# Start-up load order: when the second half of the input, the head constants and the third modulation block are fetched, and where the modulation columns are formed

A Trainium2 kernel in raw Bass, reviewed for correctness before it was run.

## The reference

~~~python
import numpy as np
import jax
import jax.numpy as jnp
def _softmax(x, axis=-1):
    return jax.nn.softmax(x, axis=axis)
def _gelu(x):
    return jax.nn.gelu(x, approximate=True)
def _silu(x):
    return jax.nn.silu(x)
def _sigmoid(x):
    return jax.nn.sigmoid(x)
def _layernorm(x, axis=-1, eps=1e-05):
    m = jnp.mean(x, axis=axis, keepdims=True)
    v = jnp.var(x, axis=axis, keepdims=True)
    return (x - m) / jnp.sqrt(v + eps)
def _scatter_add(tgt, idx, src, axis=0):
    return tgt.at[idx].add(src)
def _segment_sum(src, seg, n):
    return jax.ops.segment_sum(src, seg, n)
kernel_name = 'mk_adaln_d1_jaxref_r8_2e1a45'
def setup_inputs(seed: int=0):
    np.random.seed(seed)
    _w = jnp.asarray
    def _L0_attn_setup():
        import jax, jax.numpy as jnp
        import numpy as np
        import math
        NH, NKV, D = (32, 8, 128)
        def _alibi_slopes(n):
            cp2 = 2 ** math.floor(math.log2(n))
            base = 2.0 ** (-8.0 / cp2)
            slopes = base ** np.arange(1, cp2 + 1, dtype=np.float32)
            if cp2 != n:
                extra_base = 2.0 ** (-4.0 / cp2)
                extra = extra_base ** np.arange(1, 1 + 2 * (n - cp2), 2, dtype=np.float32)
                slopes = np.concatenate([slopes, extra])
            return slopes.astype(np.float32)
        key = jax.random.key(seed)
        k1, k2, k3 = jax.random.split(key, 3)
        B, S, H = (4, 128, 512)
        qkv_out = NH * D + 2 * NKV * D
        return {'hidden_states': jax.random.normal(k1, (B, S, H), jnp.float32) * 0.02, 'w_qkv': jax.random.normal(k2, (H, qkv_out), jnp.float32) * 0.02, 'w_o': jax.random.normal(k3, (NH * D, H), jnp.float32) * 0.02}
    _L0_attn_in = _L0_attn_setup()
    def _L0_ffn_setup():
        import jax, jax.numpy as jnp
        import numpy as np
        HIDDEN = 512
        INTER = 1376
        GROUPSIZE = 128
        PACK = 8
        def dequant_gptq(qweight, scales, zeros, groupsize):
            K = qweight.shape[0] * PACK
            N = qweight.shape[1]
            k = jnp.arange(K)
            q = qweight[k // PACK, :] >> (k % PACK * 4)[:, None] & 15
            n = jnp.arange(N)
            z = zeros[:, n // PACK] >> (n % PACK * 4)[None, :] & 15
            s = scales.astype(jnp.float32)
            zp = (z.astype(jnp.float32) + 1.0) * s
            g = k // groupsize
            return q.astype(jnp.float32) * s[g] - zp[g]
        key = jax.random.key(seed)
        ks = jax.random.split(key, 11)
        imax = 2147483647
        G_h = HIDDEN // GROUPSIZE
        G_i = (INTER + GROUPSIZE - 1) // GROUPSIZE
        x = (jax.random.normal(ks[0], (2, 256, HIDDEN), dtype=jnp.float32) * 0.5).astype(jnp.float16)
        return {'x': x, 'gate_qweight': jax.random.randint(ks[1], (HIDDEN // PACK, INTER), 0, imax, dtype=jnp.int32), 'gate_scales': (jax.random.uniform(ks[2], (G_h, INTER), dtype=jnp.float32) * 0.01 + 0.001).astype(jnp.float16), 'gate_zeros': jax.random.randint(ks[3], (G_h, INTER // PACK), 0, imax, dtype=jnp.int32), 'up_qweight': jax.random.randint(ks[4], (HIDDEN // PACK, INTER), 0, imax, dtype=jnp.int32), 'up_scales': (jax.random.uniform(ks[5], (G_h, INTER), dtype=jnp.float32) * 0.01 + 0.001).astype(jnp.float16), 'up_zeros': jax.random.randint(ks[6], (G_h, INTER // PACK), 0, imax, dtype=jnp.int32), 'down_qweight': jax.random.randint(ks[7], (INTER // PACK, HIDDEN), 0, imax, dtype=jnp.int32), 'down_scales': (jax.random.uniform(ks[8], (G_i, HIDDEN), dtype=jnp.float32) * 0.01 + 0.001).astype(jnp.float16), 'down_zeros': jax.random.randint(ks[9], (G_i, HIDDEN // PACK), 0, imax, dtype=jnp.int32)}
    _L0_ffn_in = _L0_ffn_setup()
    _L0_c = _w((lambda *s: np.random.randn(*s).astype(np.float32) * 0.05)(1, 512))
    _L0_wmod = _w((lambda *s: np.random.randn(*s).astype(np.float32) * 0.05)(512, 6 * 512) * 512 ** (-0.5))
    _d = {'L0_attn_hidden_states': _L0_attn_in['hidden_states'], 'L0_attn_w_qkv': _L0_attn_in['w_qkv'], 'L0_attn_w_o': _L0_attn_in['w_o'], 'L0_ffn_gate_qweight': _L0_ffn_in['gate_qweight'], 'L0_ffn_gate_scales': _L0_ffn_in['gate_scales'], 'L0_ffn_gate_zeros': _L0_ffn_in['gate_zeros'], 'L0_ffn_up_qweight': _L0_ffn_in['up_qweight'], 'L0_ffn_up_scales': _L0_ffn_in['up_scales'], 'L0_ffn_up_zeros': _L0_ffn_in['up_zeros'], 'L0_ffn_down_qweight': _L0_ffn_in['down_qweight'], 'L0_ffn_down_scales': _L0_ffn_in['down_scales'], 'L0_ffn_down_zeros': _L0_ffn_in['down_zeros'], 'L0_c': _L0_c, 'L0_wmod': _L0_wmod}
    _x0 = _d['L0_attn_hidden_states']
    _d['L0_attn_hidden_states'] = jax.random.normal(jax.random.fold_in(jax.random.key(seed), 1), (1, 1024, 512), dtype=_x0.dtype)
    del _x0
    return _d
def reference(L0_attn_hidden_states, L0_attn_w_qkv, L0_attn_w_o, L0_ffn_gate_qweight, L0_ffn_gate_scales, L0_ffn_gate_zeros, L0_ffn_up_qweight, L0_ffn_up_scales, L0_ffn_up_zeros, L0_ffn_down_qweight, L0_ffn_down_scales, L0_ffn_down_zeros, L0_c, L0_wmod):
    def _L0_attn_ref(hidden_states, w_qkv, w_o):
        import jax, jax.numpy as jnp
        import numpy as np
        import math
        NH, NKV, D = (32, 8, 128)
        def _alibi_slopes(n):
            cp2 = 2 ** math.floor(math.log2(n))
            base = 2.0 ** (-8.0 / cp2)
            slopes = base ** np.arange(1, cp2 + 1, dtype=np.float32)
            if cp2 != n:
                extra_base = 2.0 ** (-4.0 / cp2)
                extra = extra_base ** np.arange(1, 1 + 2 * (n - cp2), 2, dtype=np.float32)
                slopes = np.concatenate([slopes, extra])
            return slopes.astype(np.float32)
        B, S, H = hidden_states.shape
        G = NH // NKV
        scale = D ** (-0.5)
        qkv = hidden_states @ w_qkv
        q = qkv[..., :NH * D].reshape(B, S, NKV, G, D)
        k = qkv[..., NH * D:NH * D + NKV * D].reshape(B, S, NKV, D)
        v = qkv[..., NH * D + NKV * D:].reshape(B, S, NKV, D)
        scores = jnp.einsum('bqhgd,bkhd->bhgqk', q, k) * scale
        slopes = jnp.asarray(_alibi_slopes(NH)).reshape(NKV, G)
        pos = jnp.arange(S)
        rel = pos[:, None] - pos[None, :]
        sqrt_dist = jnp.sqrt(jnp.maximum(rel, 0).astype(jnp.float32))
        bias = -slopes[:, :, None, None] * sqrt_dist
        bias = jnp.where(rel[None, None] >= 0, bias, -jnp.inf)
        attn = jax.nn.softmax(scores + bias[None], axis=-1)
        out = jnp.einsum('bhgqk,bkhd->bqhgd', attn, v).reshape(B, S, NH * D)
        return out @ w_o
    def _L0_ffn_ref(x, gate_qweight, gate_scales, gate_zeros, up_qweight, up_scales, up_zeros, down_qweight, down_scales, down_zeros):
        import jax, jax.numpy as jnp
        import numpy as np
        HIDDEN = 512
        INTER = 1376
        GROUPSIZE = 128
        PACK = 8
        def dequant_gptq(qweight, scales, zeros, groupsize):
            K = qweight.shape[0] * PACK
            N = qweight.shape[1]
            k = jnp.arange(K)
            q = qweight[k // PACK, :] >> (k % PACK * 4)[:, None] & 15
            n = jnp.arange(N)
            z = zeros[:, n // PACK] >> (n % PACK * 4)[None, :] & 15
            s = scales.astype(jnp.float32)
            zp = (z.astype(jnp.float32) + 1.0) * s
            g = k // groupsize
            return q.astype(jnp.float32) * s[g] - zp[g]
        B, S, H = x.shape
        x2 = x.reshape(-1, H).astype(jnp.float32)
        Wg = dequant_gptq(gate_qweight, gate_scales, gate_zeros, GROUPSIZE)
        Wu = dequant_gptq(up_qweight, up_scales, up_zeros, GROUPSIZE)
        Wd = dequant_gptq(down_qweight, down_scales, down_zeros, GROUPSIZE)
        gate = x2 @ Wg
        up = x2 @ Wu
        inter = gate * jax.nn.sigmoid(gate) * up
        out = (inter @ Wd).astype(jnp.float16)
        return out.reshape(B, S, H)
    x = L0_attn_hidden_states
    mod = (_silu(L0_c) @ L0_wmod).reshape(L0_c.shape[0], 6, 1, -1)
    sa, ca, ga, sb, cb, gb = (mod[:, 0], mod[:, 1], mod[:, 2], mod[:, 3], mod[:, 4], mod[:, 5])
    ga = (2 * (ga >= 0) - 1) * jnp.maximum(jnp.abs(ga), 0.25)
    gb = (2 * (gb >= 0) - 1) * jnp.maximum(jnp.abs(gb), 0.25)
    h = _layernorm(x, axis=-1) * (1 + ca) + sa
    x = x + ga * _L0_attn_ref(h, L0_attn_w_qkv, L0_attn_w_o)
    h = _layernorm(x, axis=-1) * (1 + cb) + sb
    x = x + gb * _L0_ffn_ref(h, L0_ffn_gate_qweight, L0_ffn_gate_scales, L0_ffn_gate_zeros, L0_ffn_up_qweight, L0_ffn_up_scales, L0_ffn_up_zeros, L0_ffn_down_qweight, L0_ffn_down_scales, L0_ffn_down_zeros)
    return x
_drawn_inputs = setup_inputs
def setup_inputs(seed=0):
    import zlib
    import numpy as np
    out = dict(_drawn_inputs(seed))
    spreads = {}
    factors = {'L0_attn_w_qkv': 2.827, 'L0_attn_w_o': 2.807}
    for name, (base, spread) in spreads.items():
        noise = np.random.default_rng([zlib.crc32(name.encode()), seed]).standard_normal(out[name].shape)
        drawn = base * np.exp(spread * noise) if base else spread * noise
        out[name] = jnp.asarray(drawn.astype(out[name].dtype))
    for name, factor in factors.items():
        out[name] = (out[name] * factor).astype(out[name].dtype)
    return out
~~~

## The kernel before

This version passed the check below.

Parts that the change does not touch are left out, as marked.

~~~python
import numpy as np
import concourse.bass as bass
from concourse import mybir
F32 = mybir.dt.float32
F32R = mybir.dt.float32r
F16 = mybir.dt.float16
I32 = mybir.dt.int32
ALU = mybir.AluOpType
ACT = mybir.ActivationFunctionType
P = 128
S = 1024
H = 512
NH, NKV, D = 32, 8, 128
G = NH // NKV
NT = S // P
KT = H // P
HALF = 512
INTER = 1376
PACK = 8
NC_FULL, C_LAST = INTER // P, INTER % P
NCH = NC_FULL + 1
FFN_PAIRS = NC_FULL // 2 - 1
ROWS = P // PACK
MASKED = 1.0e30
EPS = 1e-5
PAIRS = NKV // 2
UNITS = 2 * NT
BLOCKS = NT * (NT + 1)
A, B = 0, 1
GATE_BANK = 0
GATE_B_BANK = 3
MOD_BANK = 6
T_BANK, O_BANK, M_BANK = 4, 6, 7
USES = ([("q", A, g) for g in range(G - 1)] + [("k", A, 0), ("v", A, 0), ("v", B, 0), ("q", A, G - 1)]
        + [("q", A, g) for g in range(G)] + [("q", B, g) for g in range(G)] + [("k", B, 0)]
        + [("q", B, g) for g in range(G)])
NU = len(USES)
RING = 4
LAG = 2
NORM_PARTS = [[slice(0, 4), slice(4, 8)], [slice(0, 8)]]
NORM_PARTS_BEFORE = [0, 2]
FINB = 4
XNB = 4
LNF = 4
PT = 3
USE_QA1, USE_QB0, USE_KB, USE_QB1 = 7, 11, 15, 16
HEAD_GROUPS = ([("q", A, g, 0) for g in range(G - 1)]
               + [("k", A, 0, 0), ("v", A, 0, 0), ("v", A, 1, 0), ("q", A, G - 1, 0), ("v", A, 2, 0), ("v", A, 3, 0),
                  ("k", A, 0, 1)] + [("v", A, t, 0) for t in range(4, NT)])
HEAD_USES = [USES.index((kind, A, 0 if kind == "v" else n)) for kind, _hd, n, _half in HEAD_GROUPS]
HEAD_BANKS = (4, 5, 6)
SCORES_AFTER = [5, 7, 8, 9]
FIRST_SLOT = 2
KB_SLOTS = (3, 5)
FILL = {}
# ... lines 56 to 60 left out
WO_AFTER = {6: [0], 8: [1], 9: [2], 10: [3]}
WO_SLOTS = {(B, 0, 1): [0, 1], (B, 1, 0): [2, 3]}
GROUPS = HEAD_GROUPS + [f[1] for hd in range(2) for i in range(NT) for f in FILL.get((hd, i), [])]
NG = len(GROUPS)
LAST_GROUP = []
# ... lines 66 to 95 left out
def build(nc, x_in, w_qkv, w_o, qw, sc, zr, c_in, w_mod, sqrt_dist, head_table, ident_in, shift_in, out):
# ... lines 97 to 137 left out
    wo_lo = place("wo_lo", [P, G, H], F32R)
    sdist = place("sdist", [P, S], F32)
    gate_a = place("gate_a", [P, H], F32)
    table = place("table", [P, PAIRS, 3, 2, G], F32)
    consts = place("consts", [P, 3, 2, G], F32)
    low = place("low", [P, 2, G], F32)
# ... lines 144 to 195 left out
    ps = nc.alloc_psum_tensor("ps", [P, 8, 512], F32)
    def r32(ap):
        return ap.bitcast(F32)
    sem = lambda name: nc.alloc_semaphore(name)
    waits_passed = sem("waits_passed")
    x_in_sem = [sem(f"x_loaded{t}") for t in range(NT)]
    c_loaded = sem("c_loaded")
    consts_loaded = sem("consts_loaded")
    mod_loaded = [sem(f"mod_loaded{m}") for m in range(6)]
    silu_step = sem("silu_step")
    silu_exp = sem("silu_exp")
# ... lines 207 to 214 left out
    gate_step = sem("gate_step")
    stat_step = sem("stat_step")
    var_ready = sem("var_ready")
    std_ready = sem("std_ready")
    xn_ready = sem("xn_ready")
    xn_moved = sem("xn_moved")
    ln_f_done = sem("ln_f_done")
    h_hi_done = sem("h_hi_done")
    h_lo_dve = sem("h_lo_dve")
    h_lo_pool = sem("h_lo_pool")
    w_loaded = [sem(f"w_loaded{i}") for i in range(RING)]
    w_hi_done = sem("w_hi_done")
    w_ready = sem("w_ready")
    wo_loaded = sem("wo_loaded")
    wo_scaled = sem("wo_scaled")
    wo_hi_done = sem("wo_hi_done")
    wo_ready = sem("wo_ready")
    head_consts = sem("head_consts")
    proj_done = sem("proj_done")
    proj_hi = sem("proj_hi")
    proj_split = sem("proj_split")
    s_done = sem("s_done")
    s_biased = sem("s_biased")
    shift_ready = sem("shift_ready")
    exp_done = sem("exp_done")
    inv_ready = sem("inv_ready")
    normed = sem("normed")
    t_done = sem("t_done")
    pt_hi_done = sem("pt_hi_done")
    pt_split = sem("pt_split")
    pv_done = sem("pv_done")
    o_hi_done = sem("o_hi_done")
    o_split = sem("o_split")
    y_done = sem("y_done")
    x_added = sem("x_added")
    shifts_loaded = sem("shifts_loaded")
    gu_loaded = [sem(f"gu_loaded{i}") for i in range(2)]
    dq_step = sem("dq_step")
    wf_ready = sem("wf_ready")
    wf_hi = sem("wf_hi")
    wf_split = sem("wf_split")
    gate_done = sem("gate_done")
    up_done = sem("up_done")
    sig_done = sem("sig_done")
    silu_done = sem("silu_done")
    act_ready = sem("act_ready")
    act_hi = sem("act_hi")
    act_split = sem("act_split")
    d_loaded = [sem(f"d_loaded{i}") for i in range(2)]
    d_used = sem("d_used")
    y2_done = sem("y2_done")
    o16_done = sem("o16_done")
    fin_step = sem("fin_step")
    fin_ready = sem("fin_ready")
    out_stored = [sem(f"out_stored{i}") for i in range(FINB)]
    def alone(eng):
        eng.sem_inc(waits_passed, 1)
    def o_parts(n):
        return (o_hi, o_lo) if n < UNITS - 1 else (last_o_hi, last_o_lo)
    def d_parts(c):
        return (d_hi[:, c % 2, :], d_lo[:, c % 2, :]) if c < NCH - 1 else (last_d_hi, last_d_lo)
    W3 = w_qkv.rearrange("(k p) n -> p k n", p=P)
    def use_columns(u, it):
        kind, hd, g = USES[u]
        if kind == "q":
            return it * (2 * G * D) + (hd * G + g) * D
        return it * (2 * D) + (NH * D + (NKV * D if kind == "v" else 0) + hd * D)
    def h_lo_done(n, k):
        if n == 0:
            return h_lo_dve, k + 1
        return (h_lo_pool, k // 2 + 1) if k % 2 else (h_lo_dve, 2 * KT + k // 2 + 1)
    LN_BANK = lambda half, f: half * KT + f
    block = nc.Block()
    with block:
        @block.sync
        def _(sp):
            for t in range(NT):
                sp.dma_start(x[:, t, :], x_in[t * P:(t + 1) * P, :]).then_inc(x_in_sem[t], 16)
            wm = w_mod.rearrange("(k p) (m n) -> p m k n", p=P, m=6)
            sp.dma_start(table[:, :, :, :, :], head_table).then_inc(consts_loaded, 16)
            sp.dma_start(sdist[:, :], sqrt_dist).then_inc(consts_loaded, 16)
            with sp.Fori(0, PAIRS) as it:
                def load_wo(hd):
                    sp.wait_ge(wo_ready, (it * 2 + hd) * G + 1)
                    alone(sp)
                    rows = bass.ds(it * (2 * G * D) + hd * G * D, G * D)
                    sp.dma_start(wo_raw[:, :, :], w_o[rows, :].rearrange("(g p) n -> p g n", p=P)
                                 ).then_inc(wo_loaded, 16)
                for u in range(NU):
                    slot = u % RING
                    sp.wait_ge(w_ready, it * NU + (u + 1))
                    alone(sp)
                    sp.dma_start(w_raw[:, slot, :, :], W3[:, :, bass.ds(use_columns(u, it), P)]
                                 ).then_inc(w_loaded[slot], 16)
                    if u == 2:
                        load_wo(A)
                    if u == USE_QA1 + G:
                        load_wo(B)
            sp.wait_ge(s_done, PAIRS * UNITS * G)
            for j, m in enumerate((4, 3)):
                sp.dma_start(wmod2[:, j, :, :], wm[:, m, :, :]).then_inc(mod_loaded[m], 16)
            sp.wait_ge(proj_done, PAIRS * NG + 1)
            sp.wait_ge(wo_ready, PAIRS * 2 * G + 1)
            sp.dma_start(shifts[:, :], shift_in).then_inc(shifts_loaded, 16)
            def load_gu(c, par, width, count):
                sp.wait_ge(wf_ready, count)
                alone(sp)
                for m in range(2):
                    cols = bass.ds(c * P, width)
                    for k in range(KT):
                        src = qw[m][k * ROWS:(k + 1) * ROWS, cols]
                        sp.dma_start(q4[:, par, m, k, 0:width],
                                     src.unsqueeze(1).to_broadcast([ROWS, PACK, width])
                                     ).then_inc(gu_loaded[par], 16)
                    sp.dma_start(s4[:, par, m, :, 0:width],
                                 sc[m][:, cols].unsqueeze(0).to_broadcast([P, KT, width])
                                 ).then_inc(gu_loaded[par], 16)
                    sp.dma_start(z4[:, par, m, :, 0:width // PACK],
                                 zr[m][:, bass.ds(c * (P // PACK), width // PACK)].unsqueeze(0)
                                 .to_broadcast([P, KT, width // PACK])).then_inc(gu_loaded[par], 16)
            with sp.Fori(0, NC_FULL // 2) as it:
                for par in range(2):
                    load_gu(it * 2 + par, par, P, it * 4 + (2 * par + 2))
            load_gu(NC_FULL, 0, C_LAST, 2 * NC_FULL + 2)
            def load_down(c):
                par, rows = c % 2, (ROWS if c < NC_FULL else C_LAST // PACK)
                sp.dma_start(qd[0:rows * PACK, par, :],
                             qw[2][c * ROWS:c * ROWS + rows, :].unsqueeze(1).to_broadcast([rows, PACK, H])
                             ).then_inc(d_loaded[par], 16)
                sp.dma_start(sd[:, par, :], sc[2][c:c + 1, :].to_broadcast([P, H])
                             ).then_inc(d_loaded[par], 16)
                sp.dma_start(zd[:, par, :], zr[2][c:c + 1, :].to_broadcast([P, H // PACK])
                             ).then_inc(d_loaded[par], 16)
            sp.wait_ge(x_added, PAIRS * UNITS + 1)
            for c in range(NCH):
                if c >= 2:
                    sp.wait_ge(wf_ready, 4 + 2 * NCH + (c - 1))
                load_down(c)
            for t in range(NT):
                sp.wait_ge(fin_ready, t + 1)
                sp.dma_start(out[t * P:(t + 1) * P, :], fin[:, t % FINB, :]).then_inc(out_stored[t % FINB], 16)
            for i in range(FINB):
                sp.wait_ge(out_stored[i], 16 * (NT // FINB))
        @block.gpsimd
        def _(pool):
            pool.sem_inc(w_ready, RING)
            pool.sem_inc(act_split, 2)
            def layer_norm(n, ln_f, half):
                for k in range(half * KT + 1, (half + 1) * KT, 2):
                    tok, f = slice(k // KT * HALF, (k // KT + 1) * HALF), k % KT
                    pool.wait_ge(h_hi_done, n * 2 * KT + k + 1)
                    pool.tensor_tensor(h_lo[:, f, tok], ln_f[:, k % LNF, :], r32(h_hi[:, f, tok]),
                                       ALU.subtract).then_inc(h_lo_pool, 1)
            with pool.Fori(0, PAIRS) as it:
                def scale_wo(hd, g):
                    pool.wait_ge(wo_loaded, it * 32 + (hd + 1) * 16)
                    pool.tensor_tensor(wo_raw[:, g, :], wo_raw[:, g, :], gate_a[:, :], ALU.mult
                                       ).then_inc(wo_scaled, 1)
# ... lines 373 to 397 left out
                for hd in range(2):
                    for i in range(NT):
                        nxt = next_unit(hd, i)
                        if nxt:
                            for g in range(G):
                                normalise(*nxt, g)
                            for u in uses_of(next_unit(*nxt)):
                                split_use(u)
                        if hd == A and i >= G:
                            scale_wo(B, i - G)
            def lo_weights(it, chunk, m, width):
                par = chunk % 2
                pool.wait_ge(wf_hi, it * 4 + (2 * chunk + m + 1))
                alone(pool)
                pool.tensor_tensor(gu_lo[:, par, m, :, 0:width],
                                   wf[:, m, 0:KT * width].rearrange("p (k n) -> p k n", k=KT),
                                   r32(gu_hi[:, par, m, :, 0:width]), ALU.subtract).then_inc(wf_split, 1)
            def lo_activation(it, par, half, width):
                pool.wait_ge(act_hi, it * 4 + (2 * par + half + 1))
                alone(pool)
                rows, c, tok = slice(0, width), bass.ds(it * 2 + par, 1), slice(half * HALF, (half + 1) * HALF)
                pool.tensor_tensor(t_lo[rows, c, tok], act2[rows, half:half + 1, :], r32(t_hi[rows, c, tok]),
                                   ALU.subtract).then_inc(act_split, 1)
            for half in range(2):
                lo_weights(0, 0, half, P)
                layer_norm(1, ln_f2, half)
            def ffn_chunk(it, par, width, following):
                if following:
                    for m in range(2):
                        lo_weights(it, par + 1, m, following)
                else:
                    lo_down(0)
                for half in range(2):
                    lo_activation(it, par, half, width)
            def lo_down(c):
                n = P if c < NC_FULL else C_LAST
                pool.wait_ge(wf_hi, 2 * NCH + c + 1)
                hi, lo = d_parts(c)
                pool.tensor_tensor(lo[0:n, :], wf[0:n, c % 2, :], r32(hi[0:n, :]), ALU.subtract
                                   ).then_inc(wf_split, 1)
            with pool.Fori(0, FFN_PAIRS) as it:
                for par in range(2):
                    ffn_chunk(it, par, P, P)
            ffn_chunk(FFN_PAIRS, 0, P, P)
            ffn_chunk(FFN_PAIRS, 1, P, C_LAST)
            ffn_chunk(FFN_PAIRS + 1, 0, C_LAST, 0)
            for c in range(1, NCH):
                lo_down(c)
        @block.scalar
        def _(act):
            act.dma_start(c_col[:, :], c_in).then_inc(c_loaded, 16)
            act.dma_start(ident[:, :], ident_in).then_inc(ident_loaded, 16)
            wm = w_mod.rearrange("(k p) (m n) -> p m k n", p=P, m=6)
            for j, m in enumerate((1, 0)):
                act.dma_start(wmod[:, j, :, :], wm[:, m, :, :]).then_inc(mod_loaded[m], 16)
            act.wait_ge(c_loaded, 16)
            nc.scalar.activation(c_tmp[:, 0, :], c_col[:, :], ACT.Exp, scale=-1.0).then_inc(silu_exp, 1)
            def move_row(n, rows):
                act.wait_ge(mod_row_done, n + 1)
                nc.scalar.activation(rows[0:1, n % 2, :], ps[0:1, 4 + n % 2, :], ACT.Copy).then_inc(mod_row_moved, 1)
            def square_root(part, tiles):
                act.wait_ge(var_ready, part + 1)
                nc.scalar.activation(std[:, tiles], moments[:, tiles, 1], ACT.Sqrt, bias=eps_col[:, 0:1]
                                     ).then_inc(std_ready, 1)
            def layer_norm(n, scale_col, bias_col, ln_f):
                for k in range(2 * KT):
                    half, f = k // KT, k % KT
                    if k == 0:
                        act.wait_ge(cols_ready, n + 1)
                    act.wait_ge(xn_moved, n * NT + (half + 1) * (NT // 2))
                    if k >= LNF:
                        act.wait_ge(*h_lo_done(n, k - LNF))
                    nc.scalar.activation(ln_f[:, k % LNF, :], ps[:, LN_BANK(half, f), :], ACT.Identity,
                                         scale=mod_cols[:, scale_col, f:f + 1],
                                         bias=mod_cols[:, bias_col, f:f + 1]).then_inc(ln_f_done, 1)
            move_row(0, mod_rows)
            square_root(0, NORM_PARTS[0][0])
            act.wait_ge(x_in_sem[NT - 1], 16)
            act.dma_start(wmod[:, 2, :, :], wm[:, 2, :, :]).then_inc(mod_loaded[2], 16)
            move_row(1, mod_rows)
            square_root(1, NORM_PARTS[0][1])
            layer_norm(0, 0, 1, ln_f)
            with act.Fori(0, PAIRS) as it:
                def project_hi(kind, hd, n, half):
                    G_i = group_index(kind, hd, n, half)
                    act.wait_ge(proj_done, it * NG + (G_i + 2))
                    bank = ps[:, group_bank(G_i), :]
                    tok = slice(half * HALF, (half + 1) * HALF)
                    if kind == "q":
                        ins = nc.scalar.activation(q_hi[:, n, tok], bank, ACT.Copy,
                                                   scale=consts[:, 0, hd, n:n + 1])
                    elif kind == "k":
                        ins = nc.scalar.activation(k_hi[:, tok], bank, ACT.Copy)
                    else:
                        ins = nc.scalar.activation(v_hi[:, :, n, :],
                                                   bank[:, 0:2 * D].rearrange("p (a d) -> p a d", a=2), ACT.Copy)
                    ins.then_inc(proj_hi, 1)
                def exponential(hd, i, g):
                    n = (hd * NT + i) * G + g
                    act.wait_ge(shift_ready, it * (UNITS * G) + (n + 1))
                    rows = probs[:, i % 2, g, 0:(i + 1) * P]
                    nc.scalar.activation(rows, rows, ACT.Exp, scale=consts[:, 2, hd, g:g + 1],
                                         bias=shift[:, i % 2, g:g + 1],
                                         accum_out=rowsum[:, i % 2, g:g + 1]).then_inc(exp_done, 1)
                def split_wo_hi(hd, g):
                    act.wait_ge(y_done, it * UNITS + (hd * NT + 1))
                    act.wait_ge(wo_scaled, it * (2 * G) + (hd * G + g + 1))
                    nc.scalar.activation(wo_hi[:, g, :], wo_raw[:, g, :], ACT.Copy).then_inc(wo_hi_done, 1)
                act.wait_ge(head_consts, it + 1)
                for j, grp in enumerate(HEAD_GROUPS):
                    project_hi(*grp)
                    if j - 1 in SCORES_AFTER:
                        exponential(A, 0, SCORES_AFTER.index(j - 1))
                    for g in WO_AFTER.get(j, []):
                        split_wo_hi(A, g)
                for hd in range(2):
                    for i in range(NT):
                        nxt = next_unit(hd, i)
                        waiting = []
                        for s in slots(i):
                            if s <= i:
                                b = block_index(hd, i, s)
                                act.wait_ge(t_done, it * BLOCKS + (b + 2))
                                act.wait_ge(pv_done, it * BLOCKS + (b + 1))
                                nc.scalar.activation(pt_hi[:, b % PT, :], ps[:, T_BANK + b % 2, :], ACT.Copy
                                                     ).then_inc(pt_hi_done, 1)
                            for g in waiting:
                                exponential(*nxt, g)
                            waiting = [g for g in range(G) if nxt and score_slots(hd, i)[g] == s]
                            for g in WO_SLOTS.get((hd, i, s), []):
                                split_wo_hi(hd, g)
                            for slot, grp, _u in FILL.get((hd, i), []):
                                if slot == s:
                                    project_hi(*grp)
                        for g in waiting:
                            exponential(*nxt, g)
                        n = hd * NT + i
                        act.wait_ge(pv_done, it * BLOCKS + (block_index(hd, i, i) + 1 + PT))
                        if n < UNITS - 1:
                            act.wait_ge(y_done, it * UNITS + (n + 1))
                        nc.scalar.activation(o_parts(n)[0][:, :], ps[:, O_BANK, :], ACT.Copy
                                             ).then_inc(o_hi_done, 1)
            def hi_weights(it, chunk, m, width):
                par = chunk % 2
                act.wait_ge(wf_ready, it * 4 + (2 * chunk + m + 5))
                if chunk > 0:
                    act.wait_ge(up_done, it * 4 + (2 * chunk - 1))
                nc.scalar.activation(gu_hi[:, par, m, :, 0:width],
                                     wf[:, m, 0:KT * width].rearrange("p (k n) -> p k n", k=KT), ACT.Copy
                                     ).then_inc(wf_hi, 1)
            def ffn_chunk(it, par, width, following):
                rows, c = slice(0, width), bass.ds(it * 2 + par, 1)
                for half in range(2):
                    n = 2 * par + half
                    act.wait_ge(gate_done, it * 4 + (n + 1))
                    act.wait_ge(silu_done, it * 4 + (n + 1))
                    nc.scalar.activation(sig[rows, :], ps[rows, 2 * n, :], ACT.Sigmoid).then_inc(sig_done, 1)
# ... lines 555 to 569 left out
            act.wait_ge(s_done, PAIRS * UNITS * G)
            act.dma_start(wmod2[:, 2, :, :], wm[:, 5, :, :]).then_inc(mod_loaded[5], 16)
            square_root(2, NORM_PARTS[1][0])
            move_row(2, mod_rows2)
# ... lines 574 to 580 left out
                for par in range(2):
                    ffn_chunk(it, par, P, P)
            ffn_chunk(FFN_PAIRS, 0, P, P)
            ffn_chunk(FFN_PAIRS, 1, P, C_LAST)
            ffn_chunk(FFN_PAIRS + 1, 0, C_LAST, 0)
            for c in range(1, NCH):
                hi_down(c)
            for t in range(NT):
                act.wait_ge(y2_done, t + 1)
                if t >= 2:
                    act.wait_ge(fin_step, t - 1)
                nc.scalar.activation(o16[:, t % 2, :], ps[:, t, :], ACT.Copy).then_inc(o16_done, 1)
        @block.vector
        def _(dve):
            dve.sem_inc(wo_ready, 1)
            dve.sem_inc(proj_split, 1)
            dve.sem_inc(s_biased, 2)
            dve.sem_inc(pt_split, 2)
            dve.sem_inc(o_split, 1)
            dve.sem_inc(x_added, 1)
            dve.sem_inc(wf_ready, 4)
            dve.sem_inc(silu_done, 1)
            dve.sem_inc(act_ready, 4)
            dve.memset(eps_col[:, :], EPS).then_inc(silu_step, 1)
            dve.wait_ge(silu_exp, 1)
            dve.tensor_scalar(c_tmp[:, 1, :], c_tmp[:, 0, :], 1.0, None, ALU.add).then_inc(silu_step, 1)
            dve.wait_ge(silu_step, 2)
            dve.reciprocal(c_tmp[:, 2, :], c_tmp[:, 1, :]).then_inc(silu_step, 1)
            dve.wait_ge(silu_step, 3)
            dve.tensor_tensor(silu_c[:, :], c_col[:, :], c_tmp[:, 2, :], ALU.mult).then_inc(silu_step, 1)
            dve.wait_ge(silu_step, 4)
            dve.tensor_copy(silu_b[:, :, :], silu_c[:, :].unsqueeze(2).to_broadcast([P, KT, P])
                            ).then_inc(silu_ready, 1)
            def statistics(t):
                dve.bn_stats(stats[:, t, :], x[:, t, :]).then_inc(stat_step, 1)
            def aggregate(tiles, count):
                dve.wait_ge(stat_step, count)
                for t in range(tiles.start, tiles.stop):
                    dve.bn_aggr(moments[:, t, :], stats[:, t, :]).then_inc(stat_step, 1)
                count += tiles.stop - tiles.start
                dve.wait_ge(stat_step, count)
                dve.sem_inc(var_ready, 1)
                return count
            def clamp(gate, size, value, count):
                dve.scalar_tensor_tensor(out=size, in0=value, scalar=-1.0, in1=value, op0=ALU.mult, op1=ALU.max
                                         ).then_inc(gate_step, 1)
                dve.wait_ge(gate_step, count + 1)
                dve.tensor_scalar(size, size, 0.25, None, ALU.max).then_inc(gate_step, 1)
                dve.tensor_scalar(value, value, 0.0, 2.0, ALU.is_ge, ALU.mult).then_inc(gate_step, 1)
                dve.wait_ge(gate_step, count + 3)
                dve.scalar_tensor_tensor(out=gate, in0=value, scalar=-1.0, in1=size, op0=ALU.add,
                                         op1=ALU.mult).then_inc(gate_step, 1)
            def normalise_rows(n, half, xn):
                for t in range(half * 4, half * 4 + 4):
                    if t >= XNB:
                        dve.wait_ge(xn_moved, n * NT + t - XNB + 1)
                    dve.tensor_scalar(xn[:, t % XNB, :], x[:, t, :], moments[:, t, 0:1], rstd[:, t:t + 1],
                                      ALU.subtract, ALU.mult).then_inc(xn_ready, 1)
            def split_rows(n, half, ln_f):
                tok = slice(half * HALF, (half + 1) * HALF)
                for f in range(KT):
                    k = half * KT + f
                    dve.wait_ge(ln_f_done, n * 2 * KT + k + 1)
                    dve.tensor_copy(h_hi[:, f, tok], ln_f[:, k % LNF, :]).then_inc(h_hi_done, 1)
                    if n == 0 or k % 2 == 0:
                        dve.wait_ge(h_hi_done, n * 2 * KT + k + 1)
                        dve.tensor_tensor(h_lo[:, f, tok], ln_f[:, k % LNF, :], r32(h_hi[:, f, tok]),
                                          ALU.subtract).then_inc(h_lo_dve, 1)
            def inverse_std(tiles, part, count):
                dve.wait_ge(std_ready, part + 1)
                dve.reciprocal(rstd[:, tiles], std[:, tiles]).then_inc(stat_step, 1)
                dve.wait_ge(stat_step, count + 1)
                return count + 1
            count = 0
            for half in range(2):
                tiles = NORM_PARTS[0][half]
                for t in range(tiles.start, tiles.stop):
                    dve.wait_ge(x_in_sem[t], 16)
                    statistics(t)
                    if t == 5:
                        dve.wait_ge(mod_done, 1)
                        dve.tensor_scalar(mod_cols[:, 0, :], ps[:, MOD_BANK, 0:KT], 1.0, None, ALU.add
                                          ).then_inc(gate_step, 1)
                        dve.tensor_copy(mod_cols[:, 1, :], ps[:, MOD_BANK, KT:2 * KT]).then_inc(gate_step, 1)
                        dve.wait_ge(gate_step, 2)
                        dve.sem_inc(cols_ready, 1)
                count = aggregate(tiles, count + 4)
                count = inverse_std(tiles, half, count)
                if half == 0:
                    normalise_rows(0, 0, xn)
            normalise_rows(0, 1, xn)
            split_rows(0, 0, ln_f)
            split_rows(0, 1, ln_f)
            dve.wait_ge(mod_done, 2)
            dve.tensor_copy(g_tmp[:, 0, :], ps[:, GATE_BANK, :]).then_inc(gate_row, 1)
            dve.wait_ge(gate_row, 1)
            clamp(gate_a[:, :], g_tmp[:, 1, :], g_tmp[:, 0, :], 2)
            dve.wait_ge(gate_step, 6)
            dve.sem_inc(gate_a_ready, 1)
            dve.wait_ge(consts_loaded, 32)
            with dve.Fori(0, PAIRS) as it:
                def project_lo(kind, hd, n, half):
                    G_i = group_index(kind, hd, n, half)
                    dve.wait_ge(proj_hi, it * NG + (G_i + 1))
                    bank = ps[:, group_bank(G_i), :]
                    tok = slice(half * HALF, (half + 1) * HALF)
                    if kind == "q":
                        ins = dve.scalar_tensor_tensor(out=q_lo[:, n, tok], in0=bank,
                                                       scalar=consts[:, 0, hd, n:n + 1],
                                                       in1=r32(q_hi[:, n, tok]), op0=ALU.mult, op1=ALU.subtract)
                    elif kind == "k":
                        ins = dve.tensor_tensor(k_lo[:, tok], bank, r32(k_hi[:, tok]), ALU.subtract)
                    else:
                        ins = dve.tensor_tensor(v_lo[:, :, n, :],
                                                bank[:, 0:2 * D].rearrange("p (a d) -> p a d", a=2),
                                                r32(v_hi[:, :, n, :]), ALU.subtract)
                    ins.then_inc(proj_split, 1)
                def bias_and_minimum(hd, i, g, blocks_before):
                    n = (hd * NT + i) * G + g
                    dve.wait_ge(s_done, it * (UNITS * G) + (n + 1))
                    dve.wait_ge(t_done, it * BLOCKS + (blocks_before + 1))
                    alone(dve)
                    w, wb = (i + 1) * P, score_width(i)
                    nb, bank = w // wb, 2 * (g % 2)
                    dve.tensor_tensor_reduce(
                        out=probs[:, i % 2, g, 0:w].rearrange("p (b n) -> p b n", b=nb),
                        in0=ps[:, bank:bank + nb, 0:wb],
                        in1=sdist[:, S - w:S].rearrange("p (b n) -> p b n", b=nb),
                        scale=1.0, scalar=3.0e38, op0=ALU.add, op1=ALU.min,
                        accum_out=low[:, i % 2, g:g + 1]).then_inc(s_biased, 1)
                    dve.wait_ge(s_biased, it * (UNITS * G) + (n + 3))
                    dve.tensor_tensor(shift[:, i % 2, g:g + 1], low[:, i % 2, g:g + 1],
                                      consts[:, 1, hd, g:g + 1], ALU.mult).then_inc(shift_ready, 1)
                def invert(hd, i, g):
                    dve.wait_ge(exp_done, it * (UNITS * G) + ((hd * NT + i) * G + g + 1))
                    dve.reciprocal(inv[:, i % 2, g:g + 1], rowsum[:, i % 2, g:g + 1]).then_inc(inv_ready, 1)
                def add_product(n):
                    i = n % NT
                    if n > NT:
                        dve.wait_ge(x_added, it * UNITS + (n + 1))
                        statistics(i - 1)
                    dve.wait_ge(y_done, it * UNITS + (n + 2))
                    dve.tensor_tensor(x[:, i, :], ps[:, product_bank(n), :], x[:, i, :], ALU.add
                                      ).then_inc(x_added, 1)
                dve.tensor_copy(consts[:, :, :, :], table[:, bass.ds(it, 1), :, :, :].rearrange(
                    "p a c h g -> p (a c) h g")).then_inc(head_consts, 1)
                dve.wait_ge(head_consts, it + 1)
                def split_wo_lo(hd, g):
                    dve.wait_ge(wo_hi_done, it * (2 * G) + (hd * G + g + 1))
                    dve.tensor_tensor(wo_lo[:, g, :], wo_raw[:, g, :], r32(wo_hi[:, g, :]), ALU.subtract
                                      ).then_inc(wo_ready, 1)
                for j, grp in enumerate(HEAD_GROUPS):
                    project_lo(*grp)
                    for g in WO_AFTER.get(j, []):
                        split_wo_lo(A, g)
                    if j in SCORES_AFTER:
                        bias_and_minimum(A, 0, SCORES_AFTER.index(j), 0)
                    if j - 2 in SCORES_AFTER:
                        invert(A, 0, SCORES_AFTER.index(j - 2))
                for hd in range(2):
                    for i in range(NT):
                        nxt = next_unit(hd, i)
                        waiting, exps = [], []
                        for s in slots(i):
# ... lines 745 to 812 left out
            dve.wait_ge(x_added, PAIRS * UNITS + 1)
            statistics(NT - 1)
            count = aggregate(slice(0, NT), count + PAIRS * (NT - 1) + 1)
            dve.tensor_copy(silu_b2[:, :, :], silu_c[:, :].unsqueeze(2).to_broadcast([P, KT, P])
# ... lines 817 to 870 left out
        def _(pe):
# ... lines 872 to 882 left out
            def modulation_columns(w, which, rows, rows_before):
                for j, m in enumerate(which):
                    pe.wait_ge(mod_loaded[m], 16)
                    for k in range(KT):
                        ins = pe.matmul(ps[0:1, 4 + j, :], silu_c[:, k:k + 1], w[:, j, k, :],
# ... lines 888 to 895 left out
            def modulation_rows(w, m, bank, silu_b):
                pe.wait_ge(mod_loaded[m], 16)
                for k in range(KT):
                    ins = pe.matmul(ps[:, bank, :], silu_b[:, k, :], w[:, 2, k, :],
# ... lines 900 to 1071 left out
def kernel(**inputs):
# ... lines 1073 to 1078 left out
    def dram(name, a):
        a = _np.ascontiguousarray(a)
        arrays[name] = a
        return nc.dram_tensor(name, a.shape, _mybir.dt.from_np(a.dtype), kind="ExternalInput").ap()
    p = _np.arange(P)[:, None]
    rel = p + (S - P) - _np.arange(S)[None, :]
    sqrt_dist = _np.where(rel >= 0, _np.sqrt(_np.maximum(rel, 0).astype(_np.float32)),
                          _np.float32(MASKED)).astype(_np.float32)
    slope_base = 2.0 ** (-8.0 / NH)
    slopes = (slope_base ** _np.arange(1, NH + 1, dtype=_np.float32)).astype(_np.float32)
    per_head = slopes.reshape(PAIRS, 1, 2, G)
    table = _np.concatenate([-_np.float32(D ** -0.5) / per_head, per_head, -per_head], axis=1)
    table = _np.broadcast_to(table[None], (P,) + table.shape).astype(_np.float32)
    shifts = _np.concatenate([_np.broadcast_to(4 * (p % PACK), (P, 1)),
                              _np.broadcast_to(4 * _np.arange(PACK), (P, PACK))], axis=1).astype(_np.int32)
    args = [
# ... lines 1095 to 1101 left out
        dram("w_mod_dram", inputs["L0_wmod"]),
        dram("sqrt_dist_dram", sqrt_dist),
        dram("head_table_dram", table),
        dram("ident_dram", _np.eye(P, dtype=_np.float32)),
        dram("shifts_dram", shifts),
        nc.dram_tensor("out_dram", (S, H), F32, kind="ExternalOutput").ap(),
# ... lines 1108 to 1112 left out
~~~

## The change

The change reorders the opening of the kernel so that the DMA engines serve the critical loads first. The second four tiles of `x` are held back until both modulation blocks needed by the first layer norm have landed. The head table and the distance row move from the SP queue to the ACT queue, behind most of `x`, because attention needs them only later. The Vector engine forms the modulation columns before it takes statistics of tile 4, so it does useful work while the second half of `x` is still arriving.

~~~diff
--- before.py
+++ after.py
@@ -288,12 +288,12 @@
     with block:
         @block.sync
         def _(sp):
             for t in range(NT):
+                if t == NT // 2:
+                    sp.wait_ge(mod_loaded[0], 16)
                 sp.dma_start(x[:, t, :], x_in[t * P:(t + 1) * P, :]).then_inc(x_in_sem[t], 16)
             wm = w_mod.rearrange("(k p) (m n) -> p m k n", p=P, m=6)
-            sp.dma_start(table[:, :, :, :, :], head_table).then_inc(consts_loaded, 16)
-            sp.dma_start(sdist[:, :], sqrt_dist).then_inc(consts_loaded, 16)
             with sp.Fori(0, PAIRS) as it:
                 def load_wo(hd):
                     sp.wait_ge(wo_ready, (it * 2 + hd) * G + 1)
                     alone(sp)
@@ -471,10 +471,12 @@
                                          scale=mod_cols[:, scale_col, f:f + 1],
                                          bias=mod_cols[:, bias_col, f:f + 1]).then_inc(ln_f_done, 1)
             move_row(0, mod_rows)
             square_root(0, NORM_PARTS[0][0])
-            act.wait_ge(x_in_sem[NT - 1], 16)
+            act.wait_ge(x_in_sem[NT - 2], 16)
             act.dma_start(wmod[:, 2, :, :], wm[:, 2, :, :]).then_inc(mod_loaded[2], 16)
+            act.dma_start(table[:, :, :, :, :], head_table).then_inc(consts_loaded, 16)
+            act.dma_start(sdist[:, :], sqrt_dist).then_inc(consts_loaded, 16)
             move_row(1, mod_rows)
             square_root(1, NORM_PARTS[0][1])
             layer_norm(0, 0, 1, ln_f)
             with act.Fori(0, PAIRS) as it:
@@ -654,17 +656,17 @@
             count = 0
             for half in range(2):
                 tiles = NORM_PARTS[0][half]
                 for t in range(tiles.start, tiles.stop):
-                    dve.wait_ge(x_in_sem[t], 16)
-                    statistics(t)
-                    if t == 5:
+                    if t == NT // 2:
                         dve.wait_ge(mod_done, 1)
                         dve.tensor_scalar(mod_cols[:, 0, :], ps[:, MOD_BANK, 0:KT], 1.0, None, ALU.add
                                           ).then_inc(gate_step, 1)
                         dve.tensor_copy(mod_cols[:, 1, :], ps[:, MOD_BANK, KT:2 * KT]).then_inc(gate_step, 1)
                         dve.wait_ge(gate_step, 2)
                         dve.sem_inc(cols_ready, 1)
+                    dve.wait_ge(x_in_sem[t], 16)
+                    statistics(t)
                 count = aggregate(tiles, count + 4)
                 count = inverse_std(tiles, half, count)
                 if half == 0:
                     normalise_rows(0, 0, xn)
~~~

## The check

The check is the build for the chip, then a run in the instruction-level simulator with its race detector on. The run must end, and the outputs must be finite and agree with the reference within bounds. The ways it can end:

A. it passes
B. a data race: two accesses to the same memory (SBUF, PSUM or DRAM) that nothing orders, a PSUM bank conflict among them
C. a semaphore race: a wait that different increments can meet, or an increment or clear that is not ordered with a wait and can change what the wait sees
D. deadlock or hang: instructions wait on each other for ever, whether the build finds the cycle, the simulator stops, or the run times out
E. NaN or inf turns up in an output or on the way
F. wrong values: finite, but they differ from the reference by more than the check allows
G. a read of memory that was never written or still holds another tile's data, or an access out of bounds
H. the build refuses the kernel: no space, an operand or instruction that the hardware rules do not allow, or a check of the builder such as low-precision accumulation
I. the chip stops the program with an error

## The review, before the run

**Deadlock over the new SP wait.** SP now stops at t = 4 on `sp.wait_ge(mod_loaded[0], 16)`. That semaphore is raised by the fourth DMA on ACT, from `for j, m in enumerate((1, 0))`. No wait precedes it on ACT, since `act.wait_ge(c_loaded, 16)` comes afterwards. Each `mod_loaded[m]` receives one DMA of 16, so 16 means landed. SP always proceeds.

**Deadlock over the earlier `mod_done` wait.** DVE now waits for `mod_done` before `statistics(4)`, where it used to wait after `statistics(5)`. The chain behind it is as follows.
- `mod_done` needs both modulation rows moved, so it needs `move_row(1)` on ACT.
- ACT reaches that after `move_row(0)`, `square_root(0, ...)` and `act.wait_ge(x_in_sem[NT - 2], 16)`.
- `square_root(0)` needs `var_ready` 1, which DVE gives after tiles 0–3.
- `x_in_sem[6]` needs only SP, which needs only `mod_loaded[0]`.

Nothing in this chain needs DVE to pass t = 4. `square_root(1)` needs `var_ready` 2, but it follows `move_row(1)`. The first `normalise_rows` has t < XNB and never waits on PE. The PE program is partly unseen. Any PE work it could wait for on tiles 4–7 already followed the `mod_done` wait before the change, because normalisation of those tiles came later then too.

**Head constants.** `table` and `sdist` still raise `consts_loaded` by 16 each, and DVE still waits for 32 before its pair loop. 32 can only mean both are complete. DVE is the visible reader of both. ACT sees only `consts`, through `head_consts`. The DMAs now sit ahead of `move_row(1)` but add no wait to those that ACT already makes before it, the last of which is `x_in_sem[6]`. The old SP loads were unordered against every early buffer, so an overlay of `table` or `sdist` with such a buffer would already have been a race. Later reuse of the space is ordered through DVE's reads, as before.

**ACT's wait on tile 6 instead of tile 7.** ACT does not read `x` in the code shown. DVE waits on each `x_in_sem[t]` directly before `statistics(t)`, tile 7 included. The old wait delayed the load into `wmod[:, 2]`, whose reader waits on `mod_loaded[2]`, and what follows it on ACT. Nothing here shows that slot sharing bytes with `x`.

**PSUM bank 6.** DVE reads `ps[:, MOD_BANK, ...]` after `mod_done`. The next writer would be the second-half transposes into `LN_BANK(1, 2)` = 6. These need rows from `normalise_rows(0, 1, xn)`, which DVE issues after the read has completed under `dve.wait_ge(gate_step, 2)`. The first-half transposes use banks 0–3.

**Counts.**
- `stat_step`: 4 statistics, 4 aggregates and 1 reciprocal make 9. The next four statistics make 13, which matches `aggregate(tiles, count + 4)`.
- `gate_step` is 2 at the wait, and `clamp` starts from 2.
- `cols_ready` is raised once, after both column writes finish.
- `t == NT // 2` is true exactly once, as the first tile of `slice(4, 8)`.

**Other loads.** Weight loads still follow the `x` loop. `w_ready` begins at 4 and `wo_ready` at 1, so the first ring fills as before.

**Build and operands.** Shapes and access patterns are unchanged, and ACT may issue plain HWDGE copies. `table`, `sdist`, `head_table` and `sqrt_dist` are all in the scope of `build`. The wait-then-static-DMA form already appears on both queues.

**Numerics.** Each operation has the same operands, and only the order of independent ones changes.

The place that deserves the least trust is the DVE wait on `mod_done` at t = 4, because the PE side of that chain is partly hidden. The argument above closes it without needing those lines.

A 0.95, B 0.015, C 0.005, D 0.015, E 0.002, F 0.003, G 0.005, H 0.004, I 0.001

Forecast: A.

## The result

The version passed the check.

## An earlier try

An earlier version of this change deadlocked:

~~~text
DeadlockException: Deadlock detected!
simulate(): machine quiescent with 43 timeline(s) still parked — deadlock:
  core 0 I-1217: parked on SemWait { wait: SyncWait { sync_type: semaphore, id: 129, ant_name: Some("var_ready"), wait_mode: sem_ge_imm, wait_value: Some(1), wait_reg: None }, receive_overhead_ns: 8 }
  core 0 I-1219: parked on DeviceAcquire { device: Engine { engine: Activation, component: WAIT_STAGE }, role: OTHER, parts: DeviceParts { mask: 65535, mode: 0 } }
  core 0 I-231: parked on SemWait { wait: SyncWait { sync_type: semaphore, id: 142, ant_name: Some("w_ready"), wait_mode: sem_ge_reg, wait_value: None, wait_reg: Some("SP_tmp_228") }, receive_overhead_ns: 0 }
  core 0 I-2373: parked on SemWait { wait: SyncWait { sync_type: semaphore, id: 122, ant_name: Some("mod_done"), wait_mode: sem_ge_imm, wait_value: Some(1), wait_reg: None }, receive_overhead_ns: 7 }
  core 0 I-2374: parked on DeviceAcquire { device: Engine { engine: DVE, component: WAIT_STAGE }, role: OTHER, parts: DeviceParts { mask: 65535, mode: 0 } }
  core 0 I-2376: parked on DeviceAcquire { device: Engine { engine: DVE, component: WAIT_STAGE }, role: OTHER, parts: DeviceParts { mask: 65535, mode: 0 } }
[cut]
~~~

From that version to this one:

~~~diff
--- before.py
+++ after.py
@@ -33,19 +33,18 @@
 T_BANK, O_BANK, M_BANK = 4, 6, 7
 USES = ([("q", A, g) for g in range(G - 1)] + [("k", A, 0), ("v", A, 0), ("v", B, 0), ("q", A, G - 1)]
         + [("q", A, g) for g in range(G)] + [("q", B, g) for g in range(G)] + [("k", B, 0)]
         + [("q", B, g) for g in range(G)])
 NU = len(USES)
 RING = 4
 LAG = 2
 NORM_PARTS = [[slice(0, 4), slice(4, 8)], [slice(0, 8)]]
 NORM_PARTS_BEFORE = [0, 2]
-MOD_COLUMNS_AFTER = 3
 FINB = 4
 XNB = 4
 LNF = 4
 PT = 3
 USE_QA1, USE_QB0, USE_KB, USE_QB1 = 7, 11, 15, 16
 HEAD_GROUPS = ([("q", A, g, 0) for g in range(G - 1)]
                + [("k", A, 0, 0), ("v", A, 0, 0), ("v", A, 1, 0), ("q", A, G - 1, 0), ("v", A, 2, 0), ("v", A, 3, 0),
                   ("k", A, 0, 1)] + [("v", A, t, 0) for t in range(4, NT)])
 HEAD_USES = [USES.index((kind, A, 0 if kind == "v" else n)) for kind, _hd, n, _half in HEAD_GROUPS]
@@ -652,27 +651,27 @@
             def inverse_std(tiles, part, count):
                 dve.wait_ge(std_ready, part + 1)
                 dve.reciprocal(rstd[:, tiles], std[:, tiles]).then_inc(stat_step, 1)
                 dve.wait_ge(stat_step, count + 1)
                 return count + 1
             count = 0
             for half in range(2):
                 tiles = NORM_PARTS[0][half]
                 for t in range(tiles.start, tiles.stop):
-                    dve.wait_ge(x_in_sem[t], 16)
-                    statistics(t)
-                    if t == MOD_COLUMNS_AFTER:
+                    if t == NT // 2:
                         dve.wait_ge(mod_done, 1)
                         dve.tensor_scalar(mod_cols[:, 0, :], ps[:, MOD_BANK, 0:KT], 1.0, None, ALU.add
                                           ).then_inc(gate_step, 1)
                         dve.tensor_copy(mod_cols[:, 1, :], ps[:, MOD_BANK, KT:2 * KT]).then_inc(gate_step, 1)
                         dve.wait_ge(gate_step, 2)
                         dve.sem_inc(cols_ready, 1)
+                    dve.wait_ge(x_in_sem[t], 16)
+                    statistics(t)
                 count = aggregate(tiles, count + 4)
                 count = inverse_std(tiles, half, count)
                 if half == 0:
                     normalise_rows(0, 0, xn)
             normalise_rows(0, 1, xn)
             split_rows(0, 0, ln_f)
             split_rows(0, 1, ln_f)
             dve.wait_ge(mod_done, 2)
             dve.tensor_copy(g_tmp[:, 0, :], ps[:, GATE_BANK, :]).then_inc(gate_row, 1)
~~~

## Which parts matter

Each of these was run through the same check:

- the change without its part at lines 292 to 295 (from `sp.dma_start(x[:, t, :], x_in[t * P:(t + 1) * P, :]).then_inc(x_in_sem`) of the kernel before: failed with a data race ("RaceCondition: Single-core race (core 0) / WRITE(table_81) without proper synchronization with prior op WRITE(table_81) that updates consts_loaded to 16, but this WRITE only waited on consts_loaded >= 0. Both are SDMA packets (numbered per (queue, engine) ring, over the whole run, in the order their producers registered them): prior is packets on HWDGE queue of SP (qSPDynamicHW) engines 0,1,2,3,4,5,6,7,8,9,10,11,12,13,14,15 (#8 on engine 0); current is packets on HWDGE queue of Activation (qActDynamicHW) engines 0,1,2,3,4,5,6,7,8,9,10,11,12,13,14,15 (#5 ")
- the change without its part at lines 475 to 477 (from `act.wait_ge(x_in_sem[NT - 1], 16)`) of the kernel before: deadlocked ("DeadlockException: Deadlock detected! / simulate(): machine quiescent with 5 timeline(s) still parked — deadlock: /   core 0 I-2460: parked on SemWait { wait: SyncWait { sync_type: semaphore, id: 110, ant_name: Some("consts_loaded"), wait_mode: sem_ge_imm, wait_value: Some(32), wait_reg: None }, receive_overhead_ns: 11 }")
- the change without its part at lines 658 to 660 (from `dve.wait_ge(x_in_sem[t], 16)`) of the kernel before: failed with a data race ("RaceCondition: Single-core race (core 0) / WRITE(stats_54) without proper synchronization with prior op WRITE(stats_54) which is DVE instruction #6, but this WRITE is only synchronized with DVE instructions through #4. / Prior Instruction I-2365 : DVE BNStats wait:S[x_loaded0]>=16 out=[dt.float32@stats_54_set:[[48, 128], [1, 6]]] in=[dt.float32@x_49_set:[[4096, 128], [1, 512]]]  update:S[stat_step]++1")

## Why

**The Vector engine's wait on `mod_done`.** This is the place where the earlier try hung, and the two versions differ only in where this block stands.

In the earlier try the block ran after `statistics(t)` at t = 3. In code order, `dve.wait_ge(mod_done, 1)` then preceded `aggregate(tiles, count + 4)`, whose `dve.sem_inc(var_ready, 1)` gives the first `var_ready`. On ACT the order is `move_row(0, mod_rows)`, `square_root(0, NORM_PARTS[0][0])`, the wait on `x_in_sem`, the DMAs, and `move_row(1, mod_rows)`.

The message shows a wait on `var_ready` for 1, which in the code shown only `square_root(0)` makes. It also shows a wait on `mod_done` for 1, which in the code shown only this block makes. So ACT stood before `move_row(1)` and DVE stood before its aggregate. The cycle closes if the first `mod_done` needs the second row moved. DVE reads columns `KT:2 * KT` of `MOD_BANK` as the second set, which fits that.

In the passing version the block runs at `if t == NT // 2:`, in the second half of the loop. By then DVE has aggregated tiles 0–3, raised `var_ready` to 1, run `inverse_std` and issued `normalise_rows(0, 0, xn)`. ACT can leave `square_root(0)` and reach `move_row(1)`. Placed at the end of t = 3, before the aggregate, it hung.

The parked list is cut and the PE lines are left out. So it is not settled whether PE also wanted the first-half rows before giving `mod_done`; both explanations fit the two runs.

**The wait on SP.** `sp.wait_ge(mod_loaded[0], 16)` stands before the DMA of tile 4. The DMA that meets it is issued on ACT ahead of ACT's first wait, `act.wait_ge(c_loaded, 16)`. SP therefore always resumes and `x_in_sem[6]` follows. Each of these semaphores takes one DMA of 16, so the count means landed data.

**Head constants.** The two DMAs on ACT raise `consts_loaded` to exactly 32, and DVE waits with `dve.wait_ge(consts_loaded, 32)` before its pair loop. With only two increments possible, 32 means both.

Two of the runs bound this. With the SP part of the change left out, both queues load `table`, and the detector reports two unordered writes of it. With the ACT part left out, neither queue loads it, and DVE parks on `consts_loaded` for 32. The move works only as a pair.

**Statistics.** Without the part at lines 658 to 660, the old wait and `statistics(t)` remain above the block and the new pair runs below it. Each tile then writes its `stats` row twice, and for tile 0, where the race is reported, nothing orders the second write after the first. In the passing version each row is written once per pass, and the counts 4, 8, 9, 13 still match `aggregate(tiles, count + 4)` and `inverse_std`.

**Bank 6.** DVE reads `ps[:, MOD_BANK, ...]` and waits for `gate_step` 2 before `normalise_rows(0, 1, xn)`. Those are the rows that `LN_BANK` sends to banks 4–7. The order of these two steps is the same as before the change.

**Not settled.** Each run leaves out a whole part. The SP wait alone, the step from tile 7 to tile 6 in ACT's wait alone, and a block kept at t = 5 with everything else changed were not run. By the code shown, the first delays SP's later DMAs, and the second lets ACT's later work, `move_row(1)` included, start one tile sooner. No run shows whether the new order is faster.

## On a chip

The hand-offs discussed rest on semaphores in the code and not on timing, so nothing shown suggests a different result on a chip. Whether the new load order saves time is open: the Trainium skill, "DMA: Bandwidth & Descriptors", says that DMAs from the SP and ACT queues share the same 16 engines and interleave, and no timing is shown.

## The review in hindsight

The forecast was right. The deciding step was to put ACT's program in order and set it against DVE's: "`square_root(0)` needs `var_ready` 1, which DVE gives after tiles 0–3." With the block at t = 4 that increment lies before the wait; in the earlier try it lay after it, and the kernel hung. The review also named this wait as the place that deserved the least trust, which the earlier try bears out.

One statement was firmer than the code allows. "`mod_done` needs both modulation rows moved" is an inference, since the PE lines are left out. The fallback argument was sounder: the old wait at t = 5 also came before any second-half row was normalised, so PE could not have needed one.

The head-constant count was checked correctly: two DMAs of 16 against a wait for 32. The run without the ACT part shows that the wait does depend on those two loads.

## What to carry to other kernels

When a wait is moved earlier on an in-order engine, list every increment that now falls behind it, and look for another engine that needs one of them before it can give what the wait is for. Here the same block passed after the first aggregate and hung before it. When a load moves from one queue to another, check that it exists exactly once: loaded twice it raced with itself, and loaded nowhere it left the reader waiting for ever.
